# A change to a kernel

A Trainium2 kernel in raw Bass. Each change is traced through the code before it is run; then its result is given, and at the end why.

## The inputs

The reference program's inputs, by name, type and shape:

~~~text
x: float32 [50000, 256]
src: int32 [50000]
dst: int32 [50000]
edge_attr_20: float32 [50000, 20]
edge_attr_3: float32 [50000, 3]
edge_attr_64: float32 [50000, 64]
edge_weight: float32 [50000]
L0_gnn_W: float32 [256, 256]
L0_gnn_b: float32 [256]
L1_gnn_W: float32 [256, 256]
L1_gnn_a_src: float32 [8, 32]
L1_gnn_a_dst: float32 [8, 32]
L1_gnn_edge_W: float32 [256, 3]
L1_gnn_edge_b: float32 [256]
L1_gnn_bias: float32 [256]
L2_gnn_W_fc: float32 [256, 256]
L2_gnn_W_e: float32 [64, 256]
L2_gnn_attn_h: float32 [8, 32]
L2_gnn_attn_e: float32 [8, 32]
L2_gnn_attn_t: float32 [8, 32]
L2_gnn_bias: float32 [8, 32]
L3_gnn_Wf1: float32 [20, 256]
L3_gnn_bf1: float32 [256]
L3_gnn_Wf2: float32 [256, 256]
L3_gnn_bf2: float32 [256]
L3_gnn_Wu1: float32 [256, 256]
L3_gnn_bu1: float32 [256]
L3_gnn_Wu2: float32 [256, 256]
L3_gnn_bu2: float32 [256]
L3_gnn_gamma: float32 [256]
L3_gnn_beta: float32 [256]
~~~

## The kernel

This version passes the check below. Parts that the changes do not touch are left out, as marked.

~~~python
from contextlib import ExitStack
import concourse.bass as bass
from concourse import mybir
P = 128
D = 256
H = 8
HD = D // H
HW = HD + 1
VW = H * HW
SW = VW + H
TW = SW + H
DW = D + 2 * H
K = D // P
# ... lines 14 to 22 left out
def signal(stage, s):
    sems, _, dmas = stage
    return sems[s if dmas else 0]
def done(stage, i, s, back=0):
    sems, slots, dmas = stage
    if dmas:
        return sems[(s - back) % slots], (i + ((s - back) // slots + 1)) * (16 * dmas)
    return sems[0], i * slots + (s - back + 1)
# ... lines 31 to 38 left out
def build(nc, N, x, src, srcT, dst, dst_next, ew, rbfT, attr3T, attr64T, w0T, b0, w1T, w1, a1, encW, bias1,
# ... lines 40 to 49 left out
    def semaphore(name):
        return nc.alloc_semaphore(fresh(name))
    def stage_of(name, slots, dmas=0):
        return [semaphore(f"{name}{s}") for s in range(slots if dmas else 1)], slots, dmas
    def sbuf(name, shape, dt):
        return nc.sbuf_tensor(fresh(name), shape, dt)
    def psum(name, shape, dt):
        return nc.psum_tensor(fresh(name), shape, dt)
    marks = nc.alloc_semaphore("marks")
    def hold(e, sem, value):
        if isinstance(value, int) and value <= 0:
            return
        e.wait_ge(sem, value)
        if e.engine in alone:
            e.sem_inc(marks, 1)
# ... lines 65 to 68 left out
    T, S0, S = dram("T", NP, D), dram("S0", NP + P, D), dram("S", NP + P, SW)
# ... lines 70 to 74 left out
    with ExitStack() as keep:
# ... lines 76 to 83 left out
        ident, before, earlier, chain, chainT, penT = [sb(n, [P, P]) for n in ("ident", "before", "earlier", "chain", "chainT", "penT")]
# ... lines 85 to 88 left out
        b0s, b1s, b2s, bf2s = [sb(n, [P, D]) for n in ("b0s", "b1s", "b2s", "bf2s")]
# ... lines 90 to 92 left out
        def setup():
            with ExitStack() as ctx:
                def tmp(name, shape, dt=F32):
                    return ctx.enter_context(sbuf(name, shape, dt))
                def sem(name):
                    return semaphore(name)
# ... lines 99 to 117 left out
                psF = ctx.enter_context(psum("psF", [P, K, 16], F32))
                psG = ctx.enter_context(psum("psG", [P, K, 16], F32))
                psE = ctx.enter_context(psum("psE", [P, 16], F32))
                loaded, zeroed, iotas, prep, tr, folds, onehot, summed, filled, rooted, parted = [sem(n) for n in (
# ... lines 122 to 132 left out
                with nc.Block() as block:
# ... lines 134 to 164 left out
                        def link(ins):
                            n[0] += 1
                            ins.then_inc(prep, 1)
                            e.wait_ge(prep, n[0])
# ... lines 169 to 212 left out
                    def _(e):
                        e.wait_ge(prep, 12)
                        e.wait_ge(iotas, 12)
                        e.transpose(psT[:], firstf[:].to_broadcast([P, P]), ident[:]).then_inc(tr, 1)
# ... lines 217 to 273 left out
                        def link(ins):
                            n[0] += 1
                            ins.then_inc(clamped, 1)
                            e.wait_ge(clamped, n[0])
# ... lines 278 to 305 left out
        def hop_edges(hop, cleared_table):
            table = (x.rearrange("p c d -> (p c) d"), T)[hop]
            with ExitStack() as ctx:
                G, NS, LAG = 2, 4, 3
                R = C // (G * NS)
                tiles = lambda n, w, dt=F32: [ctx.enter_context(sbuf(f"{n}{s}", [P, G, w], dt)) for s in range(NS)]
                rows, sums = tiles("rows", D), tiles("sums", D)
                gathered, stored = stage_of("gathered", NS, G), stage_of("stored", NS, 1)
                weighted, summed = stage_of("weighted", NS), stage_of("summed", NS)
                steps = semaphore("steps")
                started, filled = semaphore("started"), semaphore("filled")
# ... lines 317 to 322 left out
                with nc.Block() as block:
                    @block.sync
                    def _(e):
                        def stage(i, s):
# ... lines 327 to 331 left out
                            e.dma_start(nodes(cleared_table)[:, c, :], zero[:, 0:D].rearrange("p (g d) -> p g d", g=1).to_broadcast([P, G, D])).then_inc(filled, 16)
                        def store(i, s):
                            c = bass.ds(i * (G * NS) + s * G, G)
                            hold(e, *done(summed, i, s))
                            e.dma_start(nodes(S0)[:, c, :], sums[s][:]).then_inc(signal(stored, s), 16)
# ... lines 337 to 362 left out
                    def _(e):
                        for s in range(NS):
                            ins = e.memset(sums[s][:], 0.0)
                        ins.then_inc(started, 1)
                        e.wait_ge(started, 1)
                        def add(i, s):
                            hold(e, *done(weighted, i, s))
                            hold(e, *done(stored, i, s, NS))
                            for k in range(G):
                                last = sums[s][:, k - 1, 0:D] if k else sums[(s - 1) % NS][:, G - 1, 0:D]
                                ins = e.scalar_tensor_tensor(sums[s][:, k, 0:D], last, same[:, bass.ds(i * (G * NS) + (s * G + k), 1)],
                                                             rows[s][:, k, :], ALU.mult, ALU.add)
# ... lines 375 to 377 left out
                            ins.then_inc(signal(summed, s), 1)
                            hold(e, *done(summed, i, s))
# ... lines 380 to 383 left out
                        def mask(i, s):
                            hold(e, *done(found, i, s))
                            for k in range(G):
                                c = i * (G * NS) + s * G + k
                                ins = e.scalar_tensor_tensor(picked[s][:, k, :], cols[:], src_col[:, c:c + 1], psL[s % 2][:, k, 0:C],
                                                             ALU.is_equal, ALU.mult, accum_out=dsrc[:, c:c + 1])
                            ins.then_inc(signal(masked, s), 1)
                        def multiply(i, s):
# ... lines 392 to 394 left out
                            e.tensor_tensor(factor[s][:, :, 0], dsrc[:, c], w_sb[:, c], ALU.mult)\
# ... lines 396 to 407 left out
                with nc.Block() as block:
                    own, ps = ctx.enter_context(sbuf("own", [P, D], F32)), ctx.enter_context(psum("psC", [P, D], F32))
                    fetched, cleared, carried, fixed, put, reweighed = [semaphore(n) for n in (
                        "fetched", "cleared", "carried", "fixed", "put", "reweighed")]
                    @block.vector
                    def _(e):
# ... lines 414 to 417 left out
                        if hop == 0:
                            e.scalar_tensor_tensor(w_next[:], dsrc[:], 0.5, dsrc[:], ALU.mult, ALU.mult).then_inc(reweighed, 1)
                            e.wait_ge(reweighed, 1)
                            e.scalar_tensor_tensor(w_next[:], w_next[:], 0.5, dsrc[:], ALU.add, ALU.mult).then_inc(reweighed, 1)
                            e.wait_ge(reweighed, 2)
                            e.tensor_tensor(w_next[:], w_next[:], w_sb[:], ALU.mult)
                    @block.tensor
                    def _(e):
                        e.matmul(ps[:], chain[:], sums[NS - 1][:, G - 1, 0:D], start=True, stop=True).then_inc(carried, 1)
# ... lines 427 to 434 left out
        def hop_nodes():
            with ExitStack() as ctx:
                G, NS = 2, 4
                R = C // (G * NS)
                tiles = lambda n: [ctx.enter_context(sbuf(f"{n}{s}", [P, G, D], F32)) for s in range(NS)]
                xt, st, yt = tiles("xt"), tiles("st"), tiles("yt")
                loaded, gathered, stored, mixed = stage_of("loaded", NS, 1), stage_of("gathered", NS, G), stage_of("stored", NS, 1), stage_of("mixed", NS)
                with nc.Block() as block:
# ... lines 443 to 463 left out
                    def _(e):
                        def mix(i, s):
# ... lines 466 to 468 left out
                            for k in range(G):
                                c = i * (G * NS) + s * G + k
                                ins = e.scalar_tensor_tensor(yt[s][:, k, :], st[s][:, k, :], ca[:, c:c + 1], xt[s][:, k, :], ALU.mult, ALU.add)
                            ins.then_inc(signal(mixed, s), 1)
                        unrolled(R, NS, [(mix, 0)])
        def norm_of(ctx, NS, G, z, y):
            t = lambda n, w: [ctx.enter_context(sbuf(f"{n}{s}", [P, G, w], F32)) for s in range(NS)]
# ... lines 476 to 489 left out
            def ln_root(e, i, s):
                hold(e, *done(measured, i, s))
                e.activation(sd[s][:, :, 0], mean_var[s][:, :, 1], ACT.Sqrt, bias=epsc[:]).then_inc(signal(rooted, s), 1)
            def ln_invert(e, i, s):
                hold(e, *done(rooted, i, s))
                e.reciprocal(rsd[s][:, :, 0], sd[s][:, :, 0]).then_inc(signal(recip, s), 1)
            def ln_shift(e, i, s):
                hold(e, *done(recip, i, s))
                e.scalar_tensor_tensor(shift[s][:, :, 0], mean_var[s][:, :, 0], -1.0, rsd[s][:, :, 0], ALU.mult, ALU.mult)\
                    .then_inc(signal(inverted, s), 1)
            def ln_apply(e, i, s, finished):
                hold(e, *done(inverted, i, s))
                for k in range(G):
                    ins = e.activation(y[s][:, k, :], z[s][:, k, :], ACT.Identity, bias=shift[s][:, k, :], scale=rsd[s][:, k, :])
                ins.then_inc(signal(finished, s), 1)
            return ln_stats, ln_measure, ln_root, ln_invert, ln_shift, ln_apply
        def layer_nodes(layer):
            xin = x if layer == 0 else nodes((X1, X2)[layer - 1])
            xout = nodes((X1, X2, X3)[layer])
            table = layer < 2
            with ExitStack() as ctx:
                G, NS = 2, 4
                R = C // (G * NS)
                tiles = lambda n, w: [ctx.enter_context(sbuf(f"{n}{s}", [P, G, w], F32)) for s in range(NS)]
# ... lines 514 to 526 stand in the diff
                names = "combined weighed biased mixed rectified turned copied product summed normed turnedx copiedx tabled evened".split()
# ... lines 528 to 534 stand in the diff
                ln_stats, ln_measure, ln_root, ln_invert, ln_shift, ln_apply = norm_of(ctx, NS, G, z, xo)
                with nc.Block() as block:
                    @block.sync
                    def _(e):
                        def load(i, s):
                            c = bass.ds(i * (G * NS) + s * G, G)
                            hold(e, *done(st_["mixed"], i, s, NS))
                            hold(e, *done(st_["biased"], i, s, NS))
                            e.dma_start(xt[s][:], xin[:, c, :]).then_inc(signal(loaded, s), 16)
                            if layer == 0:
# ... lines 545 to 549 left out
                        def gather(i, s):
                            hold(e, *done(st_["mixed"], i, s, NS))
                            for k in range(G):
                                c = i * (G * NS) + s * G + k
                                e.indirect_dma_start(st[s][:, k, :], None, sums_table, bass.IndirectOffsetOnAxis(ap=last_i[:, c:c + 1], axis=0))\
                                    .then_inc(signal(gathered, s), 16)
                        unrolled(R, NS, [(gather, 0)])
# ... lines 557 to 562 stand in the diff
                                .then_inc(signal(st_["biased"], s), 1)
                        if table:
                            for s in range(NS):
                                ins = e.memset(tt[s][:, :, 0:VW].rearrange("p g (h w) -> p g h w", h=H)[:, :, :, HD:HW], 1.0)
                            ins.then_inc(ones, 1)
                        def combine(i, s):
                            hold(e, *done(gathered, i, s))
                            if layer == 0:
                                hold(e, *done(loaded, i, s))
                                for k in range(G):
                                    ins = e.scalar_tensor_tensor(yt[s][:, k, :], yt[s][:, k, :], cb[:, bass.ds(i * (G * NS) + (s * G + k), 1)],
# ... lines 574 to 584 stand in the diff
                                for k in range(G):
                                    ins = e.scalar_tensor_tensor(yt[s][:, k, :], yt[s][:, k, :], dinv[:, bass.ds(i * (G * NS) + (s * G + k), 1)],
                                                                 xt[s][:, k, :], ALU.mult, ALU.add)
# ... lines 588 to 597 stand in the diff
                                hold(e, *done(st_["normed"], i, s, NS))
# ... lines 599 to 606 stand in the diff
                                  + ([(invert_weights, 0)] if layer else [])
                                  + [(lambda i, s: ln_stats(e, i, s, st_["summed"]), ADD), (lambda i, s: ln_shift(e, i, s), APPLY),
                                     (mix, 0), (lambda i, s: ln_measure(e, i, s), ADD)])
                    @block.scalar
                    def _(e):
                        def rectify(i, s):
                            hold(e, *done(st_["mixed"], i, s))
                            e.activation(yt[s][:], yt[s][:], ACT.Relu, scale=0.5).then_inc(signal(st_["rectified"], s), 1)
# ... lines 615 to 618 left out
                        def copy_turned_x(i, s):
                            hold(e, *done(st_["turnedx"], i, s))
                            hold(e, *done(st_["tabled"], i, s, NS))
                            e.copy(xT[s][:].rearrange("p g d -> p (g d)"), psX[s % 2][:]).then_inc(signal(st_["copiedx"], s), 1)
                        def tabled_rows(i, s):
                            hold(e, *done(st_["tabled"], i, s))
                            hold(e, *done(stored_t, i, s, NS))
                            for k in range(G):
                                e.copy(tt[s][:, k, 0:VW].rearrange("p (h w) -> p h w", h=H)[:, :, 0:HD],
                                       psV[k][:, 0:D].rearrange("p (h d) -> p h d", h=H))
                                ins = e.copy(tt[s][:, k, VW:TW], psV[k][:, D:DW])
                            ins.then_inc(signal(st_["evened"], s), 1)
                        def apply(i, s):
# ... lines 632 to 634 left out
                            ln_apply(e, i, s, st_["normed"])
                        def store(i, s):
                            c = bass.ds(i * (G * NS) + s * G, G)
                            hold(e, *done(st_["normed"], i, s))
                            e.dma_start(xout[:, c, :], xo[s][:]).then_inc(signal(stored, s), 16)
                        def store_table(i, s):
                            c = bass.ds(i * (G * NS) + s * G, G)
                            hold(e, *done(st_["evened"], i, s))
                            if layer == 0:
# ... lines 644 to 647 left out
                        stages = [(rectify, 0), (copy_turned, TURN)] if layer == 0 else []
                        stages += [(lambda i, s: ln_root(e, i, s), ADD), (apply, APPLY), (store, APPLY + 1)]
                        if table:
                            stages += [(copy_turned_x, TURNX), (tabled_rows, TABLE), (store_table, TABLE + 1)]
                            e.wait_ge(ones, 1)
# ... lines 653 to 656 left out
                    def _(e):
# ... lines 658 to 662 left out
                        def turn_r(i, s):
                            hold(e, *done(st_["rectified"], i, s))
                            hold(e, *done(st_["copied"], i, s, 2))
                            turn(i, s, yt[s], psR[s % 2], st_["turned"])
                        def product(i, s):
                            hold(e, *done(st_["copied"], i, s))
                            hold(e, *done(st_["summed"], i, s, 2))
# ... lines 670 to 674 left out
                        def turn_x(i, s):
                            hold(e, *done(st_["normed"], i, s))
                            hold(e, *done(st_["copiedx"], i, s, 2))
                            turn(i, s, xo[s], psX[s % 2], st_["turnedx"])
# ... lines 679 to 686 left out
                        stages = [(turn_r, TURN), (product, PRODUCT)] if layer == 0 else []
# ... lines 688 to 691 left out
        def attention_edges(layer):
            with ExitStack() as ctx:
                G, NS, LAG = 2, 4, 3
                R = C // (G * NS)
                tiles = lambda n, w, dt=F32, p=P: [ctx.enter_context(sbuf(f"{n}{s}", [p, G, w], dt)) for s in range(NS)]
                table, dtable = (T1, T1) if layer == 1 else (T2, ET)
                W, WD = table.shape[1], dtable.shape[1]
                rows, rowsd, sums = tiles("rows", W), tiles("rowsd", WD), tiles("sums", SW)
# ... lines 700 to 706 stand in the diff
                encoded, rectified, scored, exped, summed = (stage_of(n, NS) for n in ("encoded", "rectified", "scored", "exped", "summed"))
                steps, bsteps, started = [semaphore(n) for n in ("steps", "bsteps", "started")]
                heads = lambda a: a.rearrange("p (h w) -> p h w", h=H)
                with nc.Block() as block:
                    @block.sync
                    def _(e):
                        e.wait_ge(started, 1)
                        edge_attr = attr3T if layer == 1 else attr64T
# ... lines 715 to 718 left out
                        def store(i, s):
                            c = bass.ds(i * (G * NS) + s * G, G)
                            hold(e, *done(summed, i, s))
                            e.dma_start(nodes(S)[:, c, :], sums[s][:]).then_inc(signal(stored, s), 16)
# ... lines 723 to 726 left out
                    def _(e):
                        def gather(i, s):
                            hold(e, *done(summed, i, s, NS))
                            for k in range(G):
                                c = i * (G * NS) + s * G + k
                                e.indirect_dma_start(rowsd[s][:, k, :], None, dtable, bass.IndirectOffsetOnAxis(ap=dst_i[:, c:c + 1], axis=0))\
                                    .then_inc(signal(gathered, s), 16)
                                e.indirect_dma_start(rows[s][:, k, :], None, table, bass.IndirectOffsetOnAxis(ap=src_i[:, c:c + 1], axis=0))\
                                    .then_inc(signal(gathered, s), 16)
                        unrolled(R, NS, [(gather, 0)])
                    @block.tensor
                    def _(e):
# ... lines 739 to 748 stand in the diff
                        unrolled(R, NS, [(encode, 0)])
                    @block.scalar
# ... lines 751 to 762 stand in the diff
                        for s in range(NS):
                            ins = e.memset(sums[s][:], 0.0)
                            if layer == 1:
                                ins = e.memset(attr[s][:], 1.0)
                        ins.then_inc(started, 1)
                        e.wait_ge(started, 1)
                        SC = 8 if layer == 1 else 6
                        def score(i, s):
                            n = [0]
                            def link(ins):
                                n[0] += 1
                                ins.then_inc(steps, 1)
                                e.wait_ge(steps, i * (NS * SC) + (s * SC + n[0]))
                            hold(e, *done(gathered, i, s))
                            hold(e, *done(stored, i, s, NS))
                            hold(e, *done(summed, i, s, NS))
                            hold(e, *done(exped, i, s, NS))
                            if layer == 1:
# ... lines 781 to 787 stand in the diff
                            else:
                                hold(e, *done(encoded, i, s))
                                link(e.tensor_tensor(dot[s][:], rows[s][:, :, VW:SW], rowsd[s][:], ALU.add))
                                link(e.tensor_tensor(dot[s][:], dot[s][:], psE[s % 2][:, 0:G * H].rearrange("p (g h) -> p g h", g=G), ALU.add))
                            link(e.scalar_tensor_tensor(lg[s][:], dot[s][:], 0.2, dot[s][:], ALU.mult, ALU.max))
                            for k in range(G):
                                pc = pen[:, bass.ds(i * (G * NS) + (s * G + k), 1)]
                                last = sums[s][:, k - 1, VW:SW] if k else sums[(s - 1) % NS][:, G - 1, VW:SW]
                                e.tensor_scalar(mp[s][:, k, :], last, pc, None, ALU.add)
                                link(e.scalar_tensor_tensor(sums[s][:, k, VW:SW], last, pc, lg[s][:, k, :], ALU.add, ALU.max))
                            link(e.tensor_tensor(diff[s][:, :, 0:H], mp[s][:], sums[s][:, :, VW:SW], ALU.subtract))
                            e.tensor_tensor(diff[s][:, :, H:2 * H], lg[s][:], sums[s][:, :, VW:SW], ALU.subtract).then_inc(signal(scored, s), 1)
                            assert n[0] == SC
                        def add(i, s):
                            hold(e, *done(exped, i, s))
                            wide = lambda a: a.rearrange("p g (h w) -> p g h w", w=1).to_broadcast([P, G, H, HW])
                            v = rows[s][:, :, 0:VW].rearrange("p g (h w) -> p g h w", h=H)
                            e.tensor_tensor(v, v, wide(ex[s][:, :, H:2 * H]), ALU.mult)
                            B = 2 * G - 1
                            n = 0
                            for k in range(G):
# ... lines 809 to 817 stand in the diff
                                    e.wait_ge(bsteps, i * (NS * B) + (s * B + n))
                            ins.then_inc(signal(summed, s), 1)
                            hold(e, *done(summed, i, s))
                        unrolled(R, NS, [(score, 0), (add, 1)])
                with nc.Block() as block:
                    end = sums[NS - 1][:, G - 1, :]
                    t = lambda n, sh: ctx.enter_context(sbuf(n, sh, F32))
                    own, mall, eT, mc, mn, r, dm = (t("own", [P, SW]), t("mall", [P, H, P]), t("eT", [P, H, P]), t("mc", [P, H]),
                                                    t("mn", [P, H]), t("r", [P, H]), t("dm", [P, H]))
                    psM = ctx.enter_context(psum("psM", [P, H, P], F32))
                    psC = ctx.enter_context(psum("psC", [P, 512], F32))
                    fetched, cleared, turned, fx, exd, put = [semaphore(n) for n in (
# ... lines 830 to 839 left out
                    def _(e):
                        for h in range(H):
                            mm = e.transpose(psM[:, h, :], end[:, VW + h:VW + h + 1].to_broadcast([P, P]), ident[:])
# ... lines 843 to 852 left out
                    def _(e):
                        e.wait_ge(fx, 5)
                        e.activation(mall[:], mall[:], ACT.Exp).then_inc(exd, 1)
                        e.activation(r[:], dm[:], ACT.Exp).then_inc(exd, 1)
                    @block.vector
                    def _(e):
                        n = [0]
                        def link(ins):
                            n[0] += 1
                            ins.then_inc(fx, 1)
                            e.wait_ge(fx, n[0])
                        e.memset(own[:], 0.0).then_inc(cleared, 1)
                        e.wait_ge(turned, 1)
                        link(e.tensor_tensor(mall[:], psM[:], penT[:].rearrange("p (h q) -> p h q", h=1).to_broadcast([P, H, P]), ALU.add))
                        link(e.tensor_reduce(mc[:], mall[:], AX, ALU.max))
                        e.wait_ge(fetched, 16)
                        link(e.tensor_tensor(mn[:], mc[:], own[:, VW:SW], ALU.max))
                        link(e.tensor_tensor(dm[:], own[:, VW:SW], mn[:], ALU.subtract))
                        link(e.tensor_tensor(mall[:], mall[:], mn[:].rearrange("p (h q) -> p h q", q=1).to_broadcast([P, H, P]), ALU.subtract))
# ... lines 872 to 874 left out
                        link(e.tensor_tensor(heads(own[:, 0:VW]), heads(own[:, 0:VW]), r[:].rearrange("p (h w) -> p h w", w=1).to_broadcast([P, H, HW]), ALU.mult))
                        e.wait_ge(turned, 3)
                        link(e.tensor_tensor(own[:, 0:VW], own[:, 0:VW], psC[:, 0:VW], ALU.add))
                        link(e.tensor_copy(own[:, VW:SW], mn[:]))
        def filter_edges():
            with ExitStack() as ctx:
                G, NS, LAG = 2, 4, 3
                R = C // (G * NS)
                tiles = lambda n, w, dt=F32, p=P: [ctx.enter_context(sbuf(f"{n}{s}", [p, G, w], dt)) for s in range(NS)]
                NG = rbfT.shape[0]
                rbf = tiles("rbf", P, F32, NG)
                rows, comb, eq, low = tiles("rows", D), tiles("comb", D), tiles("eq", P), tiles("low", P)
                hid = [ctx.enter_context(sbuf(f"hid{s}", [P, K, G * P], F32)) for s in range(NS)]
                fl = tiles("fl", D)
                sc, cnt, ai = tiles("sc", 1), tiles("cnt", 1), tiles("ai", 1, I32)
                bank = lambda n: ctx.enter_context(psum(n, [P, 512], F32))
                psH, psI, psF, psM = [[bank(f"{n}{j}") for j in range(2)] for n in ("psH", "psI", "psF", "psM")]
                gathered, added, attred = stage_of("gathered", NS, G), stage_of("added", NS, G), stage_of("attred", NS, 1)
                stages = [stage_of(n, NS) for n in (
                    "columned", "hidden", "sourced", "active", "filtered", "compared", "message", "joined", "copied")]
                columned, hidden, sourced, active, filtered, compared, message, joined, copied = stages
                steps, msteps = [semaphore(n) for n in ("steps", "msteps")]
                with nc.Block() as block:
# ... lines 898 to 905 left out
                    def _(e):
                        def gather(i, s):
                            hold(e, *done(message, i, s, NS))
                            for k in range(G):
                                c = i * (G * NS) + s * G + k
                                e.indirect_dma_start(rows[s][:, k, :], None, X3, bass.IndirectOffsetOnAxis(ap=dst_i[:, c:c + 1], axis=0))\
# ... lines 912 to 922 left out
                    def _(e):
                        def hide(i, s):
# ... lines 925 to 932 left out
                            for k in range(G):
                                mm = e.transpose(psI[s % 2][:, k * P:(k + 1) * P], sc[s][:, k, :].to_broadcast([P, P]), ident[:])
                            mm.then_inc(signal(sourced, s), 1)
                        def filt(i, s):
                            hold(e, *done(active, i, s))
                            hold(e, *done(message, i, s, 2))
                            for k in range(G):
                                for m in range(K):
                                    mm = e.matmul(psF[s % 2][:, k * D:(k + 1) * D], hid[s][:, m, k * P:(k + 1) * P], wf2s[:, m, :],
                                                  start=m == 0, stop=m == K - 1)
                            mm.then_inc(signal(filtered, s), 1)
                        def join(i, s):
                            hold(e, *done(message, i, s))
                            hold(e, *done(compared, i, s))
                            hold(e, *done(copied, i, s, 2))
                            for k in range(G):
                                mm = e.matmul(psM[s % 2][:, k * D:(k + 1) * D], eq[s][:, k, :], fl[s][:, k, :], start=True, stop=True)
                            mm.then_inc(signal(joined, s), 1)
                        unrolled(R, NS, [(hide, 0), (filt, 1), (join, 2)])
                    @block.scalar
                    def _(e):
# ... lines 954 to 956 left out
                        def activate(i, s):
                            hold(e, *done(hidden, i, s))
                            hold(e, *done(message, i, s, NS))
                            for m in range(K):
                                ins = e.activation(hid[s][:, m, :], psH[s % 2][:, m * G * P:(m + 1) * G * P], ACT.Silu, bias=bf1s[:, m:m + 1])
# ... lines 962 to 968 left out
                    def _(e):
                        def compare(i, s):
# ... lines 971 to 973 left out
                            for k in range(G):
# ... lines 975 to 977 left out
                                e.scalar_tensor_tensor(low[s][:, k, :], turned_k, src_f[:, c], earlier[:], ALU.is_equal, ALU.mult,
# ... lines 979 to 982 left out
                            e.wait_ge(steps, i * (NS * base) + (s * base + G + 1))
                            c = bass.ds(i * (G * NS) + s * G, G)
                            e.tensor_tensor(cnt[s][:, :, 0], cnt[s][:, :, 0], srcmt[:, c], ALU.mult).then_inc(steps, 1)
                            e.wait_ge(steps, i * (NS * base) + (s * base + G + 2))
                            e.tensor_scalar(ai[s][:], cnt[s][:], trash[:], None, ALU.add).then_inc(signal(compared, s), 1)
                        def multiply(i, s):
# ... lines 989 to 998 stand in the diff
                G, NS = 2, 4
                R = C // (G * NS)
                t = lambda n: [ctx.enter_context(sbuf(f"{n}{s}", [P, K, G * P], F32)) for s in range(NS)]
                agg, more = [[ctx.enter_context(sbuf(f"{n}{s}", [P, G, D], F32)) for s in range(NS)] for n in ("agg", "more")]
                aT, hid, ht = t("aT"), t("hid"), t("ht")
                psA, psH, psO = [[ctx.enter_context(psum(f"{n}{j}", [P, K, G * P], F32)) for j in range(2)] for n in ("psA", "psH", "psO")]
                loaded, stored = stage_of("loaded", NS, 2), stage_of("stored", NS, 1)
                stages = [stage_of(n, NS) for n in ("summed", "turned", "copied", "hidden", "active", "updated", "biased", "measured")]
                summed, turned, copied, hidden, active, updated, biased, measured = stages
                with nc.Block() as block:
                    @block.sync
                    def _(e):
                        def load(i, s):
# ... lines 1012 to 1014 left out
                            e.dma_start(more[s][:], nodes(A[1])[:, c, :]).then_inc(signal(loaded, s), 16)
# ... lines 1016 to 1022 left out
                    def _(e):
                        def turn(i, s):
                            hold(e, *done(summed, i, s))
# ... lines 1026 to 1045 left out
                    def _(e):
                        def activate(i, s):
                            hold(e, *done(hidden, i, s))
                            hold(e, *done(updated, i, s, NS))
                            for m in range(K):
                                ins = e.activation(hid[s][:, m, :], psH[s % 2][:, m, :], ACT.Silu, bias=bu1s[:, m:m + 1])
                            ins.then_inc(signal(active, s), 1)
                        def bias(i, s):
# ... lines 1054 to 1056 left out
                            for m in range(K):
                                ins = e.activation(ht[s][:, m, :], psO[s % 2][:, m, :], ACT.Identity, bias=bu2s[:, m:m + 1])
                            ins.then_inc(signal(biased, s), 1)
                        unrolled(R, NS, [(activate, 1), (bias, 2)])
                    @block.vector
                    def _(e):
                        def add(i, s):
                            hold(e, *done(loaded, i, s))
                            e.tensor_tensor(agg[s][:], agg[s][:], more[s][:], ALU.add).then_inc(signal(summed, s), 1)
# ... lines 1066 to 1078 left out
        def finish_nodes():
            with ExitStack() as ctx:
                G, NS = 2, 4
                R = C // (G * NS)
                mv, sd, scale, shift = [ctx.enter_context(sbuf(n, [P, K, w], F32)) for n, w in (("bmv", 2), ("bsd", 1), ("scale", 1), ("shift", 1))]
                ht = [ctx.enter_context(sbuf(f"ht{s}", [P, K, G * P], F32)) for s in range(NS)]
                xt, z, xo = [[ctx.enter_context(sbuf(f"{n}{s}", [P, G, D], F32)) for s in range(NS)] for n in ("xt", "z", "xo")]
                ps = [ctx.enter_context(psum(f"psN{j}", [P, G, D], F32)) for j in range(NS)]
                loaded, stored = stage_of("loaded", NS, 2), stage_of("stored", NS, 1)
                stages = [stage_of(n, NS) for n in ("normed", "turned", "summed", "finished")]
                normed, turned, summed, finished = stages
                ln_stats, ln_measure, ln_root, ln_invert, ln_shift, ln_apply = norm_of(ctx, NS, G, z, xo)
                agged, rooted, scaled = [semaphore(n) for n in ("agged", "brooted", "scaled")]
                with nc.Block() as block:
                    @block.sync
                    def _(e):
                        def load(i, s):
                            hold(e, *done(turned, i, s, NS))
                            e.dma_start(ht[s][:], HT[:, :, bass.ds(i * (G * NS * P) + s * (G * P), G * P)]).then_inc(signal(loaded, s), 16)
                            hold(e, *done(summed, i, s, NS))
# ... lines 1099 to 1101 left out
                    def _(e):
                        def turn(i, s):
                            hold(e, *done(normed, i, s))
                            hold(e, *done(summed, i, s, NS))
# ... lines 1106 to 1111 left out
                    def _(e):
                        e.wait_ge(agged, 1)
                        e.activation(sd[:, :, 0], mv[:, :, 1], ACT.Sqrt, bias=epsc[:]).then_inc(rooted, 1)
                        e.wait_ge(scaled, 4)
                        def batch_norm(i, s):
                            hold(e, *done(loaded, i, s))
                            for m in range(K):
                                ins = e.activation(ht[s][:, m, :], ht[s][:, m, :], ACT.Identity, bias=shift[:, m, :], scale=scale[:, m, :])
                            ins.then_inc(signal(normed, s), 1)
# ... lines 1121 to 1130 left out
                    def _(e):
# ... lines 1132 to 1135 left out
                        e.reciprocal(sd[:], sd[:]).then_inc(scaled, 1)
                        e.wait_ge(scaled, 1)
                        e.tensor_tensor(scale[:, :, 0], sd[:, :, 0], gms[:], ALU.mult).then_inc(scaled, 1)
                        e.wait_ge(scaled, 2)
                        e.tensor_tensor(shift[:, :, 0], scale[:, :, 0], mv[:, :, 0], ALU.mult).then_inc(scaled, 1)
                        e.wait_ge(scaled, 3)
                        e.tensor_tensor(shift[:, :, 0], bts[:], shift[:, :, 0], ALU.subtract).then_inc(scaled, 1)
                        def add(i, s):
                            hold(e, *done(turned, i, s))
                            hold(e, *done(finished, i, s, NS))
                            e.scalar_tensor_tensor(z[s][:], xt[s][:], 2.0, ps[s][:], ALU.mult, ALU.add).then_inc(signal(summed, s), 1)
                        unrolled(R, NS, [(add, 2), (lambda i, s: ln_invert(e, i, s), 3), (lambda i, s: ln_stats(e, i, s, summed), 2),
# ... lines 1148 to 1195 left out
~~~

## The check

Each version is built for the chip and then run in the instruction-level simulator with its race detector on. The run must end, and the outputs must be finite and agree with the reference within bounds. A version can fail by a data race, a semaphore race, a deadlock, NaN or inf, wrong values, a read of memory that it has not written, or a refusal by the build. The simulator fills memory that was never written with NaN and refuses most reads of bytes that still belong to an earlier tile. The race detector takes semaphore waits and drains, with what follows from them, as order. Queue order serves between TensorE's matmuls and transposes, except in the row-tile case below; on another engine it does not order a compute instruction's write after an earlier compute instruction's read, whatever the distance. It also counts as data races, when nothing orders them, two engines on one PSUM bank and 32-partition quadrant, reads included; two matmuls from different row tiles of one tiling mode into one bank and quadrant; and two Pool instructions in which different Q7 cores both read or both write the same 16 partitions, the cores being counted from each operand's start partition. A wait on an engine's compute instruction covers its earlier compute instructions. Most reads of SBUF or PSUM bytes last written under another tensor's name are refused, padding included.

## Change 1, to the kernel above

~~~diff
--- before.py
+++ after.py
@@ -514,13 +514,15 @@
                 sums_table = S if layer else S0
                 xt, st, xb, z, xo = tiles("xt", D), tiles("st", sums_table.shape[1]), tiles("xb", D), tiles("z", D), tiles("xo", D)
                 yt, rT = (tiles("yt", D), tiles("rT", D)) if layer == 0 else (None, None)
-                den = tiles("den", H) if layer else None
                 xT, tt = (tiles("xT", D), tiles("tt", TW)) if table else (None, None)
                 bank = lambda n, w: ctx.enter_context(psum(n, [P, w], F32))
                 psR = [bank(f"psR{j}", G * D) for j in range(2)] if layer == 0 else None
                 psZ = [bank(f"psZ{j}", G * D) for j in range(2)] if layer == 0 else None
                 psX = [bank(f"psX{j}", G * D) for j in range(2)] if table else None
                 psV = [bank(f"psV{j}", 512) for j in range(2)] if table else None
+                if layer:
+                    psBias, psDen, psMix = bank("psBias", D), bank("psDen", NS * G * H), [bank(f"psMix{j}", G * D) for j in range(2)]
+                    den = [psDen[:, s * G * H:(s + 1) * G * H].rearrange("p (g h) -> p g h", g=G) for s in range(NS)]
                 weights = (w1s, w2s, None)[layer]
                 NL = 2 if layer == 0 else 1
                 gathered = stage_of("gathered", NS, G)
@@ -528,7 +530,7 @@
                 st_ = {n: stage_of(n, NS) for n in names}
                 loaded, stored = stage_of("loaded", NS, NL), stage_of("stored", NS, 1)
                 stored_t = stage_of("stored_t", NS, 1 + layer % 2)
-                ones = semaphore("ones")
+                ones, spread_bias = semaphore("ones"), semaphore("spread_bias")
                 TURN, PRODUCT, ADD = 1, 2, 3 if layer == 0 else 1
                 APPLY = ADD + 1
                 TURNX, TABLE = APPLY + 1, APPLY + 2
@@ -557,6 +559,10 @@
                     @block.vector
                     def _(e):
                         bias = (b0s, b1s, b2s)[layer]
+                        if layer:
+                            e.tensor_copy(psBias[:], bias[:]).then_inc(spread_bias, 1)
+                            e.wait_ge(spread_bias, 1)
+                            bias = psBias
                         def add_bias(i, s):
                             hold(e, *done(loaded, i, s))
                             e.tensor_tensor(xb[s][:], xt[s][:], bias[:].rearrange("p (g d) -> p g d", g=1).to_broadcast([P, G, D]), ALU.add)\
@@ -574,11 +580,11 @@
                                                                  st[s][:, k, 0:D], ALU.mult, ALU.add)
                             else:
                                 v = st[s][:, :, 0:VW].rearrange("p g (h w) -> p g h w", h=H)
-                                ins = e.tensor_scalar(den[s][:], v[:, :, :, HD], 1e-10, None, ALU.max)
+                                ins = e.tensor_scalar(den[s], v[:, :, :, HD], 1e-10, None, ALU.max)
                             ins.then_inc(signal(st_["combined"], s), 1)
                         def invert_weights(i, s):
                             hold(e, *done(st_["combined"], i, s))
-                            e.reciprocal(den[s][:], den[s][:]).then_inc(signal(st_["weighed"], s), 1)
+                            e.reciprocal(den[s], den[s]).then_inc(signal(st_["weighed"], s), 1)
                         def mix(i, s):
                             if layer == 0:
                                 hold(e, *done(st_["combined"], i, s))
@@ -588,10 +594,10 @@
                                 ins.then_inc(signal(st_["mixed"], s), 1)
                                 return
                             hold(e, *done(st_["weighed"], i, s))
-                            hold(e, *done(st_["normed"], i, s, NS))
+                            hold(e, *done(st_["summed"], i, s, 2))
                             v = st[s][:, :, 0:VW].rearrange("p g (h w) -> p g h w", h=H)
-                            e.tensor_tensor(z[s][:].rearrange("p g (h d) -> p g h d", h=H), v[:, :, :, 0:HD],
-                                            den[s][:].rearrange("p g (h w) -> p g h w", w=1).to_broadcast([P, G, H, HD]), ALU.mult)\
+                            e.tensor_tensor(psMix[s % 2][:].rearrange("p (g h d) -> p g h d", g=G, h=H), v[:, :, :, 0:HD],
+                                            den[s].rearrange("p g (h w) -> p g h w", w=1).to_broadcast([P, G, H, HD]), ALU.mult)\
                                 .then_inc(signal(st_["mixed"], s), 1)
                         def add(i, s):
                             if layer == 0:
@@ -599,8 +605,9 @@
                                 hold(e, *done(st_["product"], i, s))
                                 more = psZ[s % 2][:].rearrange("p (g d) -> p g d", g=G)
                             else:
+                                hold(e, *done(st_["normed"], i, s, NS))
                                 hold(e, *done(st_["mixed"], i, s))
-                                more = z[s][:]
+                                more = psMix[s % 2][:].rearrange("p (g d) -> p g d", g=G)
                             hold(e, *done(st_["biased"], i, s))
                             e.tensor_tensor(z[s][:], more, xb[s][:], ALU.add).then_inc(signal(st_["summed"], s), 1)
                         unrolled(R, NS, [(combine, 0), (add_bias, 0), (add, ADD), (lambda i, s: ln_invert(e, i, s), APPLY)]
@@ -700,7 +707,10 @@
                 KA = 4 if layer == 1 else attr64T.shape[0]
                 attr = tiles("attr", P, F32, KA)
                 enc = tiles("enc", D) if layer == 1 else None
-                lg, dot, mp, diff, ex = tiles("lg", H), tiles("dot", H), tiles("mp", H), tiles("diff", 2 * H), tiles("ex", 2 * H)
+                lg, dot, mp, diff = tiles("lg", H), tiles("dot", H), tiles("mp", H), tiles("diff", 2 * H)
+                psX = [ctx.enter_context(psum(f"psX{j}", [P, 512], F32)) for j in range(2)]
+                ex = [psX[s % 2][:, 0:G * 2 * H].rearrange("p (g h) -> p g h", g=G) for s in range(NS)]
+                psD = ctx.enter_context(psum("psD", [P, 512], F32))
                 EW = D if layer == 1 else H
                 psE = [ctx.enter_context(psum(f"psE{j}", [P, 512], F32)) for j in range(2)]
                 gathered, stored, attred = stage_of("gathered", NS, 2 * G), stage_of("stored", NS, 1), stage_of("attred", NS, 1)
@@ -739,10 +749,7 @@
                         weights = encs if layer == 1 else fes
                         def encode(i, s):
                             hold(e, *done(attred, i, s))
-                            if layer == 1:
-                                hold(e, *done(rectified, i, s, 2))
-                            else:
-                                hold(e, *done(scored, i, s, 2))
+                            hold(e, *done(scored, i, s, 2))
                             for k in range(G):
                                 mm = e.matmul(psE[s % 2][:, k * EW:(k + 1) * EW], attr[s][:, k, :], weights[:], start=True, stop=True)
                             mm.then_inc(signal(encoded, s), 1)
@@ -751,12 +758,11 @@
                     def _(e):
                         def rectify(i, s):
                             hold(e, *done(encoded, i, s))
-                            hold(e, *done(scored, i, s, NS))
-                            e.activation(enc[s][:].rearrange("p g d -> p (g d)"), psE[s % 2][:], ACT.Relu).then_inc(signal(rectified, s), 1)
+                            e.activation(psE[s % 2][:], psE[s % 2][:], ACT.Relu).then_inc(signal(rectified, s), 1)
                         def exponentials(i, s):
                             hold(e, *done(scored, i, s))
-                            hold(e, *done(summed, i, s, NS))
-                            e.activation(ex[s][:], diff[s][:], ACT.Exp).then_inc(signal(exped, s), 1)
+                            hold(e, *done(summed, i, s, 2))
+                            e.activation(ex[s], diff[s][:], ACT.Exp).then_inc(signal(exped, s), 1)
                         unrolled(R, NS, ([(rectify, 0)] if layer == 1 else []) + [(exponentials, 0)])
                     @block.vector
                     def _(e):
@@ -781,7 +787,8 @@
                                 hd = rowsd[s][:, :, 0:VW].rearrange("p g (h w) -> p g h w", h=H)[:, :, :, 0:HD]
                                 e4 = enc[s][:].rearrange("p g (h d) -> p g h d", h=H)
                                 hold(e, *done(rectified, i, s))
-                                link(e.tensor_tensor(e4, e4, hd, ALU.mult))
+                                r4 = psE[s % 2][:].rearrange("p (g h d) -> p g h d", g=G, h=H)
+                                link(e.tensor_tensor(e4, r4, hd, ALU.mult))
                                 link(e.tensor_reduce(dot[s][:], e4, AX, ALU.add))
                                 link(e.tensor_tensor(dot[s][:], dot[s][:], rows[s][:, :, VW:SW], ALU.add))
                                 link(e.tensor_tensor(dot[s][:], dot[s][:], rowsd[s][:, :, SW:TW], ALU.add))
@@ -809,9 +816,9 @@
                                 last = sums[s][:, k - 1, 0:VW] if k else sums[(s - 1) % NS][:, G - 1, 0:VW]
                                 r = ex[s][:, k, 0:H].rearrange("p (h w) -> p h w", w=1).to_broadcast([P, H, HW])
                                 n += 1
-                                e.tensor_tensor(heads(sums[s][:, k, 0:VW]), heads(last), r, ALU.mult).then_inc(bsteps, 1)
+                                e.tensor_tensor(heads(psD[:, 0:VW]), heads(last), r, ALU.mult).then_inc(bsteps, 1)
                                 e.wait_ge(bsteps, i * (NS * B) + (s * B + n))
-                                ins = e.tensor_tensor(sums[s][:, k, 0:VW], sums[s][:, k, 0:VW], rows[s][:, k, 0:VW], ALU.add)
+                                ins = e.tensor_tensor(sums[s][:, k, 0:VW], psD[:, 0:VW], rows[s][:, k, 0:VW], ALU.add)
                                 if k < G - 1:
                                     n += 1
                                     ins.then_inc(bsteps, 1)
@@ -989,10 +996,10 @@
                             hold(e, *done(filtered, i, s))
                             hold(e, *done(joined, i, s, NS))
                             hold(e, *done(gathered, i, s))
-                            e.tensor_tensor(fl[s][:], psF[s % 2][:].rearrange("p (g d) -> p g d", g=G),
-                                            bf2s[:].rearrange("p (g d) -> p g d", g=1).to_broadcast([P, G, D]), ALU.add).then_inc(msteps, 1)
+                            filt = psF[s % 2][:].rearrange("p (g d) -> p g d", g=G)
+                            e.tensor_tensor(filt, filt, bf2s[:].rearrange("p (g d) -> p g d", g=1).to_broadcast([P, G, D]), ALU.add).then_inc(msteps, 1)
                             e.wait_ge(msteps, i * NS + (s + 1))
-                            e.tensor_tensor(fl[s][:], fl[s][:], rows[s][:], ALU.mult).then_inc(signal(message, s), 1)
+                            e.tensor_tensor(fl[s][:], filt, rows[s][:], ALU.mult).then_inc(signal(message, s), 1)
                         unrolled(R, NS, [(compare, 0), (multiply, 1)])
         def update_nodes():
             with ExitStack() as ctx:
~~~

### Trace

1. The hunks, in order.
- `layer_nodes`: SBUF `den` goes. For `layer` 1 and 2, PSUM `psBias` [P,256], `psDen` [P,64] and `psMix0/1` [P,512] are new; `den[s]` is 16 columns of `psDen`.
- New semaphore `spread_bias`; VectorE copies `bias` into `psBias`, and `add_bias` reads it.
- `combine` and `invert_weights` use `den[s]` in PSUM.
- `mix` writes `psMix[s % 2]` and waits `summed` back 2; `add` reads it and takes over the `normed` back NS wait.
- `attention_edges`: `ex[s]` becomes 32 columns of `psX[s % 2]`; `psD` is new.
- `encode` waits `scored` back 2; `rectify` works in place on `psE` and loses `scored` back NS; `exponentials` waits `summed` back 2; `score` reads `psE` as `r4`; `add` stages through `psD`.
- `filter_edges`: the bias is added in place in `psF[s % 2]`.

2. PSUM space. The Trainium skill (PSUM — Partial Sum Buffer) gives 8 banks of 2 KiB per partition.
- Layer 1, bytes: `psX` 2×2048, `psV` 2×2048, `psBias` 1024, `psDen` 256, `psMix` 2×2048, total 13568. At one bank each that is 8 banks, exactly 16384.
- If `psBias` and `psDen` are packed together, both are touched by VectorE only. `psMix` could then start at byte 9472, off a bank boundary, again VectorE only, and after `psX` and `psV`.
- Layer 2 has no table: 4 tensors.
- `attention_edges`: `psX` 2, `psD` 1, `psE` 2, then `psM` [P,8,128] = 4096 bytes, 2 banks, and `psC` 1, all in one `ctx`. That is 8×2048 = 16384, a fit with nothing spare; each new tensor is a whole bank, so alignment of `psE`, `psM`, `psC` is kept. Lines 830 to 852 are mostly left out.

3. Operand legality. The same page allows VectorE one tensor input from PSUM and requires 4-byte writes; all new PSUM tensors are F32.
- `add_bias`: `xt` SBUF, `psBias` PSUM.
- `mix`: `v` SBUF, `den[s]` PSUM, output PSUM.
- `reciprocal`: one input.
- `add`: `psMix` and SBUF `xb`.
- `score`: `r4` PSUM, `hd` SBUF.
- attention `add`: `v` with `ex`; `heads(last)` SBUF with `r` PSUM; `psD` with `rows`.
- `multiply`: `filt` with `bf2s`, then `filt` with `rows`.
None has two PSUM inputs. `add_bias` sits in the `@block.vector` block, so GpSimd does not meet `psBias`.

4. First writers. `psBias` is written whole by `tensor_copy`, and `e.wait_ge(spread_bias, 1)` precedes every read. `den[s]` is written by `combine`. `psMix` is written over all 512 columns by `mix`. `enc[s]` is now written by the first `score` link before `tensor_reduce` reads it. `psD[:, 0:VW]`, 264 columns, is written before its read. `ex[s]` columns 0:32 are written by `Exp`, and only those are read. For layer 1, `EW` = 256 and two matmuls fill all 512 columns of `psE`.

5. `den[s]`: is the write in `combine` for step t ordered after `mix` of step t−4 read it? `gather` holds `done(st_["mixed"], i, s, NS)`, and `combine` holds `gathered`. For i=1, s=0: value 4+(0−4+1) = 1, the first `mix`. The chain orders it. `reciprocal` waits `combined`, `mix` waits `weighed`. Other slots share the bank but on the same engine.

6. `psMix`: `mix(t)` waits `summed` ≥ t−1, which is `add(t−2)`, the last reader of that bank. t=0,1 give −1, 0 and are skipped; t=2 needs 1; t=5 (i=1, s=1) needs 4+0 = 4, `add(3)`, bank 1. Deadlock? `add` has lag ADD=1, so `add(t−2)` is issued a tick before `mix(t)`. The body of `unrolled` is left out; its lags are read from the call sites. `add(t)` waits `mixed` ≥ t+1, issued one tick earlier.

7. `z[s]`: the first writer is now `add`. It holds `normed` back NS, ScalarE's `ln_apply` read of `z[s]`. That `apply` follows `ln_shift`, `ln_invert`, `ln_root` and `measured`, so the VectorE statistics read of `z[s]` lies before it too. `apply(t−4)` needs `ln_shift(t−4)` at tick t−2, ahead of `add(t)` at tick t+1; no cycle forms.

8. `psE`, layer 1. TensorE writes, ScalarE rewrites after `encoded`, VectorE reads after `rectified`. `encode(t)` waits `scored` ≥ t−1: the last instruction of `score(t−2)`, which covers the earlier `r4` read and, through `rectified`, ScalarE's accesses. Steps t±1 use the other bank. The matmuls have `start=True`, so they overwrite ScalarE's data. The dropped wait in `rectify` guarded `enc[s]`; now VectorE's own write follows the `link` waits of `score(t−4)`, whose second link covers the `tensor_reduce` read. The link count stays 4+1+2+1 = 8 = SC.

9. `ex`. ScalarE writes `psX[t % 2]` in `exponentials(t)` after `scored` ≥ t+1 and `summed` ≥ t−1, the end of `add(t−2)`, last reader of that bank. t=2 waits for 1; t=4 (i=1, s=0) for 4−1 = 3, `add(2)`, bank 0. VectorE order by tick: `score(t)`, `add(t−1)`. While ScalarE writes bank t%2, `add(t−1)` reads the other bank. `add(t)` waits `exped` ≥ t+1. `add(t−2)` needs only `exped(t−2)`, so no deadlock. `exponentials(t+2)` cannot start before `add(t)` signals, so the bank never has two engines.

10. `psD` has one buffer and two uses in each `add`. With G=2, B=3, trip i=0, s=0:
- k=0: multiply writes `psD`, `bsteps` 1, wait ≥1. The add reads `psD`; `k < G - 1` holds, so `bsteps` 2 and `e.wait_ge(bsteps, ... + n)` with n=2.
- k=1: the multiply rewrites `psD` after that wait; `bsteps` 3, wait ≥3. The add reads `psD` and increments `summed`; `hold(e, *done(summed, i, s))` waits ≥1.
- Next trip, the k=0 write follows that hold. For i=1, s=2 the waits are 12+6+1..3 = 19..21, three increments a trip.
Both write-after-read pairs have a wait. The first write of `sums[s][:, k, 0:VW]` remains behind the `stored` back NS hold in `score(t)`.

11. `psF`. `multiply(t)` holds `filtered`, rewrites `psF[s % 2]` in place, waits `msteps` ≥ t+1, reads it, and signals `message`. `filt(t+2)` holds `message` back 2 before its `start=m == 0` matmuls. The Trainium skill (PSUM — Partial Sum Buffer) states that VectorE writes leave the written-bits alone and that the first matmul clears them and overwrites; k=0 finishes its two matmuls before k=1 starts. `fl[s]` is written after `joined` back NS. The value is still (psF + bias) × rows.

12. Weighing. No printed line leaves an access unordered, no operand pair is illegal, and the arithmetic is unchanged in F32. The tightest points are space, 8 of 8 banks in two places, and the in-place PSUM operands. The riskiest new access is the rewrite of `psD` at k=1 after its read at k=0, closed by the `bsteps` wait under `if k < G - 1`; next is `Exp` into `psX`, closed by `done(summed, i, s, 2)`. The version is expected to pass, with a build refusal as the remaining risk.

Verdict before the run: it passes the check (chance of passing: 77 in 100).

### Result

The version passed the check. It also gave the right result on a Trainium2 chip.

## Why change 1 passed

A near version failed with a data race:

~~~text
PsumBankConflict: PSUM bank conflict (core 0): Activation WRITE(psX_1) and the earlier DVE READ(psX_1) both use PSUM bank 0, partitions 0-31, and nothing orders them: the earlier instruction is DVE instruction #5217 and engine Activation is only synchronized with DVE instructions through #5215.
Prior Instruction I-48906 : DVE TensorTensor out=[dt.float32@psD0_1_set:[[264, 128], [1, 264]]] in=[dt.float32@sums3_3_set+272:[[544, 128], [1, 264]], dt.float32@psX_1_set:[[128, 128], [1, 8], [0, 33]]] op=AluOpType.mult  update:S[bsteps_1]++1
[cut]
~~~

From that version to this one:

~~~diff
--- before.py
+++ after.py
@@ -709,7 +709,7 @@
                 enc = tiles("enc", D) if layer == 1 else None
                 lg, dot, mp, diff = tiles("lg", H), tiles("dot", H), tiles("mp", H), tiles("diff", 2 * H)
-                psX = ctx.enter_context(psum("psX", [P, NS, G, 2 * H], F32))
-                ex = [psX[:, s, :, :] for s in range(NS)]
-                psD = [ctx.enter_context(psum(f"psD{j}", [P, VW], F32)) for j in range(2)]
+                psX = [ctx.enter_context(psum(f"psX{j}", [P, 512], F32)) for j in range(2)]
+                ex = [psX[s % 2][:, 0:G * 2 * H].rearrange("p (g h) -> p g h", g=G) for s in range(NS)]
+                psD = ctx.enter_context(psum("psD", [P, 512], F32))
                 EW = D if layer == 1 else H
                 psE = [ctx.enter_context(psum(f"psE{j}", [P, 512], F32)) for j in range(2)]
@@ -762,5 +762,5 @@
                         def exponentials(i, s):
                             hold(e, *done(scored, i, s))
-                            hold(e, *done(summed, i, s, NS))
+                            hold(e, *done(summed, i, s, 2))
                             e.activation(ex[s], diff[s][:], ACT.Exp).then_inc(signal(exped, s), 1)
                         unrolled(R, NS, ([(rectify, 0)] if layer == 1 else []) + [(exponentials, 0)])
@@ -817,7 +817,7 @@
                                 r = ex[s][:, k, 0:H].rearrange("p (h w) -> p h w", w=1).to_broadcast([P, H, HW])
                                 n += 1
-                                e.tensor_tensor(heads(psD[k][:]), heads(last), r, ALU.mult).then_inc(bsteps, 1)
+                                e.tensor_tensor(heads(psD[:, 0:VW]), heads(last), r, ALU.mult).then_inc(bsteps, 1)
                                 e.wait_ge(bsteps, i * (NS * B) + (s * B + n))
-                                ins = e.tensor_tensor(sums[s][:, k, 0:VW], psD[k][:], rows[s][:, k, 0:VW], ALU.add)
+                                ins = e.tensor_tensor(sums[s][:, k, 0:VW], psD[:, 0:VW], rows[s][:, k, 0:VW], ALU.add)
                                 if k < G - 1:
                                     n += 1
~~~

The weakest place is `ex` in `attention_edges`, written by ScalarE and read by VectorE in PSUM. The Trainium skill (PSUM — Partial Sum Buffer) states that two engines on one bank and quadrant collide even at disjoint columns, and the message applies the same rule.

The near version held all four slots in `psum("psX", [P, NS, G, 2 * H], F32)`: 128 fp32, 512 bytes, one bank. The earlier access, I-48906, reads `psX_1` and `sums3_3_set+272`, so it is the k=0 multiply of `add` at s=0. The write is likely `exponentials` of the next step. That step waits for `scored` and for `summed` back NS. With `(add, 1)`, `add(t−1)` follows `score(t)`, so neither wait covers it, which fits "through #5215" against #5217. In the original kernel `ex` lay in SBUF tiles, where the bank rule does not apply.

Here `psX[s % 2]`, each `[P, 512]`, puts neighbouring steps in different banks. The previous reader of the same bank, `add(t−2)`, is ordered by `hold(e, *done(summed, i, s, 2))`: at t=4 the value is 3, the end of `add(2)`. The `scored` wait likely covers that reader too; two banks with back NS was not run.

The trace in hindsight. Step 9 decided it: "While ScalarE writes bank t%2, `add(t−1)` reads the other bank". Step 12 ranked the `psD` rewrite first and credited `Exp` to the back-2 wait alone; the near version's message points to the bank split as the protection against the neighbouring step.

Steps 6, 7 and 9 took tick order from the left-out `unrolled`, step 7 also relied on the left-out statistics stages, and step 2 left the PSUM placement open. The result settles the two doubts of step 12: both allocations, counted at 8 of 8 banks, build, and the in-place PSUM operands gave right values on the chip.

To carry over. When a slotted buffer passed between two engines moves from SBUF to PSUM, check which slots share a 2 KiB bank. A write to one slot must be ordered against the other engine's access to every slot in that bank and quadrant, including the pipeline step still in flight.
